# Mixture-of-experts tail: expert hidden products interleaved with the top-k rounds, all gated activations kept, second-layer weights loaded once, PSUM banks rotated

A Trainium2 kernel in raw Bass, reviewed for correctness before it was run.

## The reference

~~~python
import numpy as np
import jax
import jax.numpy as jnp
def _softmax(x, axis=-1):
    return jax.nn.softmax(x, axis=axis)
def _gelu(x):
    return jax.nn.gelu(x, approximate=True)
def _silu(x):
    return jax.nn.silu(x)
def _sigmoid(x):
    return jax.nn.sigmoid(x)
def _layernorm(x, axis=-1, eps=1e-05):
    m = jnp.mean(x, axis=axis, keepdims=True)
    v = jnp.var(x, axis=axis, keepdims=True)
    return (x - m) / jnp.sqrt(v + eps)
def _scatter_add(tgt, idx, src, axis=0):
    return tgt.at[idx].add(src)
def _segment_sum(src, seg, n):
    return jax.ops.segment_sum(src, seg, n)
kernel_name = 'mk_decoder_postln_d1_seqx_r8_7327cc'
def setup_inputs(seed: int=0):
    np.random.seed(seed)
    _w = jnp.asarray
    def _rec_inputs():
        import jax
        import jax.numpy as jnp
        _rk = jax.random.key(seed)
        x = -0.000929 + 1 * jax.random.normal(jax.random.fold_in(_rk, 1), (4, 256, 128), jnp.float32)
        _lenS = 256 - jax.random.randint(jax.random.fold_in(_rk, 7), (4,), 0, max(1, 256 // 4) + 1, jnp.int32)
        _lenS2 = 1601 - jax.random.randint(jax.random.fold_in(_rk, 8), (4,), 0, max(1, 1601 // 4) + 1, jnp.int32)
        _ctx_1024P = jax.random.normal(jax.random.fold_in(_rk, 11), (4, 16, 128), jnp.float32)
        _ctx_1024c = jax.random.dirichlet(jax.random.fold_in(_rk, 511), 0.3 * jnp.ones((16,), jnp.float32), (4, 1601))
        _ctx_1024t = jnp.einsum('bsk,bkd->bsd', _ctx_1024c, _ctx_1024P)
        _ctx_1024t = _ctx_1024t * jax.lax.rsqrt(jnp.mean(jnp.square(_ctx_1024t)) + 1e-12) * 0.953939
        ctx_1024 = 0.000227908 + 0.99994 * (_ctx_1024t + 0.3 * jax.random.normal(jax.random.fold_in(_rk, 611), (4, 1601, 128), jnp.float32))
        fside_BxSxS2_0 = jax.random.uniform(jax.random.fold_in(_rk, 12), (4, 256, 1601), jnp.float32, 0.0, 0.999998)
        _validS = jnp.arange(256)[None, :] < _lenS[:, None]
        _validS2 = jnp.arange(1601)[None, :] < _lenS2[:, None]
        _causal = jnp.tril(jnp.ones((256, 256), dtype=bool))
        mask_Bx1x1xS2_ff0 = jnp.where(jnp.ones((4, 1, 1, 1601), dtype=bool), 0.0, -1000000000.0).astype(jnp.float32)
        return (x, ctx_1024, fside_BxSxS2_0, mask_Bx1x1xS2_ff0)
    x, ctx_1024, fside_BxSxS2_0, mask_Bx1x1xS2_ff0 = _rec_inputs()
    def _L0_attn_setup():
        import jax, jax.numpy as jnp
        import numpy as np
        import math
        B, T, D, H = (2, 256, 128, 16)
        DH = D // H
        def rotate_half(x):
            x1 = x[..., ::2]
            x2 = x[..., 1::2]
            return jnp.stack((-x2, x1), axis=-1).reshape(x.shape)
        key = jax.random.key(seed)
        k1, k2, k3 = jax.random.split(key, 3)
        x = jax.random.normal(k1, (B, T, D), dtype=jnp.float32)
        Wqkv = jax.random.normal(k2, (3 * D, D), dtype=jnp.float32) * (1.0 / math.sqrt(D))
        Wo = jax.random.normal(k3, (D, D), dtype=jnp.float32) * (1.0 / math.sqrt(D))
        return {'x': x, 'Wqkv': Wqkv, 'Wo': Wo}
    _L0_attn_all = _L0_attn_setup()
    _L0_attn_in = {k: v for k, v in _L0_attn_all.items() if k in ('Wqkv', 'Wo')}
    del _L0_attn_all
    def _L0_xattn_setup():
        import jax, jax.numpy as jnp
        import numpy as np
        B, F, T = (2, 64, 64)
        D, N, H = (128, 16, 64)
        K = 32
        FILT = 512
        L = 4
        EPS = 1e-06
        def _glorot(key, shape, fan_in, fan_out):
            lim = np.sqrt(6.0 / (fan_in + fan_out)).astype(np.float32)
            return jax.random.uniform(key, shape, jnp.float32, -lim, lim)
        def _norm(x):
            m = jnp.mean(x, axis=-1, keepdims=True)
            s = jnp.sqrt(jnp.mean((x - m) ** 2, axis=-1, keepdims=True))
            return (x - m) / (s + EPS)
        def _attention(x, src, dist, bias, Wq, Wk, Wv, Wo, Wth, bth, Wto, bto):
            q = jnp.einsum('bfd,dnh->bfnh', x, Wq) * H ** (-0.5)
            k = jnp.einsum('btd,dnh->btnh', src, Wk)
            v = jnp.einsum('btd,dnh->btnh', src, Wv)
            hbias = jax.nn.relu(dist[..., None] @ Wth + bth)
            qs_bias = (hbias @ Wto + bto)[..., 0]
            logits = jnp.einsum('btnh,bfnh->bnft', k, q)
            logits = logits + bias + qs_bias[:, None]
            w = jax.nn.softmax(logits, axis=-1)
            out = jnp.einsum('bnft,btnh->bfnh', w, v)
            return jnp.einsum('bfnh,nhd->bfd', out, Wo)
        key = jax.random.key(seed)
        ks = jax.random.split(key, 18)
        inp = {'decoder_inputs': jax.random.normal(ks[0], (B, F, D), jnp.float32), 'encoder_outputs': jax.random.normal(ks[1], (B, T, D), jnp.float32), 'decoder_times_dist': jax.random.uniform(ks[2], (B, F, F), jnp.float32), 'decoder_encoder_times_dist': jax.random.uniform(ks[3], (B, F, T), jnp.float32), 'dec_self_attn_bias': jnp.zeros((B, 1, 1, F), jnp.float32), 'enc_dec_attn_bias': jnp.zeros((B, 1, 1, T), jnp.float32), 'Wq': _glorot(ks[4], (L, D, N, H), D, D), 'Wk': _glorot(ks[5], (L, D, N, H), D, D), 'Wv': _glorot(ks[6], (L, D, N, H), D, D), 'Wo': _glorot(ks[7], (L, N, H, D), D, D), 'Wth': _glorot(ks[8], (L, 1, K), 1, K), 'bth': jnp.zeros((L, K), jnp.float32), 'Wto': _glorot(ks[9], (L, K, 1), K, 1), 'bto': jnp.zeros((L, 1), jnp.float32), 'Wf1': _glorot(ks[10], (L, D, FILT), D, FILT), 'bf1': jnp.zeros((L, FILT), jnp.float32), 'Wf2': _glorot(ks[11], (L, FILT, D), FILT, D), 'bf2': jnp.zeros((L, D), jnp.float32)}
        return inp
    _L0_xattn_all = _L0_xattn_setup()
    _L0_xattn_in = {k: v for k, v in _L0_xattn_all.items() if k in ('Wq', 'Wk', 'Wv', 'Wo', 'Wth', 'bth', 'Wto', 'bto', 'Wf1', 'bf1', 'Wf2', 'bf2')}
    del _L0_xattn_all
    def _L0_ffn_setup():
        import jax, jax.numpy as jnp
        import numpy as np
        B, T, C, H, E = (4, 256, 128, 256, 8)
        CAPACITY_FACTOR = 1.0
        key = jax.random.key(seed)
        ks = jax.random.split(key, 5)
        scale = 0.02
        return {'x': jax.random.normal(ks[0], (B, T, C), dtype=jnp.float32), 'Wg': jax.random.normal(ks[1], (E, C), dtype=jnp.float32) * scale, 'W1': jax.random.normal(ks[2], (E, H, C), dtype=jnp.float32) * scale, 'W2': jax.random.normal(ks[3], (E, C, H), dtype=jnp.float32) * scale, 'W3': jax.random.normal(ks[4], (E, H, C), dtype=jnp.float32) * scale}
    _L0_ffn_all = _L0_ffn_setup()
    _L0_ffn_in = {k: v for k, v in _L0_ffn_all.items() if k in ('Wg', 'W1', 'W2', 'W3')}
    del _L0_ffn_all
    return {'x': x, 'ctx_1024': ctx_1024, 'fside_BxSxS2_0': fside_BxSxS2_0, 'mask_Bx1x1xS2_ff0': mask_Bx1x1xS2_ff0, 'L0_attn_Wqkv': _L0_attn_in['Wqkv'], 'L0_attn_Wo': _L0_attn_in['Wo'], 'L0_xattn_Wq': _L0_xattn_in['Wq'], 'L0_xattn_Wk': _L0_xattn_in['Wk'], 'L0_xattn_Wv': _L0_xattn_in['Wv'], 'L0_xattn_Wo': _L0_xattn_in['Wo'], 'L0_xattn_Wth': _L0_xattn_in['Wth'], 'L0_xattn_bth': _L0_xattn_in['bth'], 'L0_xattn_Wto': _L0_xattn_in['Wto'], 'L0_xattn_bto': _L0_xattn_in['bto'], 'L0_xattn_Wf1': _L0_xattn_in['Wf1'], 'L0_xattn_bf1': _L0_xattn_in['bf1'], 'L0_xattn_Wf2': _L0_xattn_in['Wf2'], 'L0_xattn_bf2': _L0_xattn_in['bf2'], 'L0_ffn_Wg': _L0_ffn_in['Wg'], 'L0_ffn_W1': _L0_ffn_in['W1'], 'L0_ffn_W2': _L0_ffn_in['W2'], 'L0_ffn_W3': _L0_ffn_in['W3']}
def reference(x, ctx_1024, fside_BxSxS2_0, mask_Bx1x1xS2_ff0, L0_attn_Wqkv, L0_attn_Wo, L0_xattn_Wq, L0_xattn_Wk, L0_xattn_Wv, L0_xattn_Wo, L0_xattn_Wth, L0_xattn_bth, L0_xattn_Wto, L0_xattn_bto, L0_xattn_Wf1, L0_xattn_bf1, L0_xattn_Wf2, L0_xattn_bf2, L0_ffn_Wg, L0_ffn_W1, L0_ffn_W2, L0_ffn_W3):
    import jax
    import jax.numpy as jnp
    def _L0_attn_ref(x, Wqkv, Wo):
        import jax, jax.numpy as jnp
        import numpy as np
        import math
        B, T, D, H = (2, 256, 128, 16)
        DH = D // H
        def rotate_half(x):
            x1 = x[..., ::2]
            x2 = x[..., 1::2]
            return jnp.stack((-x2, x1), axis=-1).reshape(x.shape)
        b, t, d = x.shape
        pos = jnp.arange(t, dtype=jnp.float32)
        freqs = jnp.exp(-math.log(10000.0) * jnp.arange(0, DH, 2, dtype=jnp.float32) / DH)
        angles = pos[:, None] * freqs[None, :]
        angles = jnp.repeat(angles, 2, axis=-1)
        sin = jnp.sin(angles)[None, None, :, :]
        cos = jnp.cos(angles)[None, None, :, :]
        qkv = x @ Wqkv.T
        q, k, v = jnp.split(qkv, 3, axis=-1)
        q = q.reshape(b, t, H, DH).transpose(0, 2, 1, 3)
        k = k.reshape(b, t, H, DH).transpose(0, 2, 1, 3)
        v = v.reshape(b, t, H, DH).transpose(0, 2, 1, 3)
        q = cos * q + rotate_half(q) * sin
        k = cos * k + rotate_half(k) * sin
        scores = jnp.einsum('bhqd,bhkd->bhqk', q, k) / math.sqrt(DH)
        causal = jnp.tril(jnp.ones((t, t), dtype=bool))
        scores = jnp.where(causal, scores, -jnp.inf)
        attn = jax.nn.softmax(scores, axis=-1)
        out = jnp.einsum('bhqk,bhkd->bhqd', attn, v)
        out = out.transpose(0, 2, 1, 3).reshape(b, t, d)
        return out @ Wo.T
    def _L0_xattn_ref(decoder_inputs, encoder_outputs, decoder_times_dist, decoder_encoder_times_dist, dec_self_attn_bias, enc_dec_attn_bias, Wq, Wk, Wv, Wo, Wth, bth, Wto, bto, Wf1, bf1, Wf2, bf2):
        import jax, jax.numpy as jnp
        import numpy as np
        B, F, T = (2, 64, 64)
        D, N, H = (128, 16, 64)
        K = 32
        FILT = 512
        L = 4
        EPS = 1e-06
        def _glorot(key, shape, fan_in, fan_out):
            lim = np.sqrt(6.0 / (fan_in + fan_out)).astype(np.float32)
            return jax.random.uniform(key, shape, jnp.float32, -lim, lim)
        def _norm(x):
            m = jnp.mean(x, axis=-1, keepdims=True)
            s = jnp.sqrt(jnp.mean((x - m) ** 2, axis=-1, keepdims=True))
            return (x - m) / (s + EPS)
        def _attention(x, src, dist, bias, Wq, Wk, Wv, Wo, Wth, bth, Wto, bto):
            q = jnp.einsum('bfd,dnh->bfnh', x, Wq) * H ** (-0.5)
            k = jnp.einsum('btd,dnh->btnh', src, Wk)
            v = jnp.einsum('btd,dnh->btnh', src, Wv)
            hbias = jax.nn.relu(dist[..., None] @ Wth + bth)
            qs_bias = (hbias @ Wto + bto)[..., 0]
            logits = jnp.einsum('btnh,bfnh->bnft', k, q)
            logits = logits + bias + qs_bias[:, None]
            w = jax.nn.softmax(logits, axis=-1)
            out = jnp.einsum('bnft,btnh->bfnh', w, v)
            return jnp.einsum('bfnh,nhd->bfd', out, Wo)
        x = decoder_inputs
        for i in range(L):
            y = _attention(_norm(x), encoder_outputs, decoder_encoder_times_dist, enc_dec_attn_bias, Wq[i], Wk[i], Wv[i], Wo[i], Wth[i], bth[i], Wto[i], bto[i])
            x = x + y
            y = jax.nn.relu(_norm(x) @ Wf1[i] + bf1[i]) @ Wf2[i] + bf2[i]
            x = x + y
        return _norm(x)
    def _L0_ffn_ref(x, Wg, W1, W2, W3):
        import jax, jax.numpy as jnp
        import numpy as np
        B, T, C, H, E = (4, 256, 128, 256, 8)
        CAPACITY_FACTOR = 1.0
        b, t, c = x.shape
        e = Wg.shape[0]
        n = b * t
        capacity = max(1, int(CAPACITY_FACTOR * n / e))
        x_flat = x.reshape(n, c)
        scores = (x_flat @ Wg.T).T
        top_vals, token_idx = jax.lax.top_k(scores, capacity)
        token_w = jax.nn.softmax(top_vals, axis=-1)
        xg = x_flat[token_idx]
        h = jax.nn.silu(jnp.einsum('eic,ehc->eih', xg, W1)) * jnp.einsum('eic,ehc->eih', xg, W3)
        y = jnp.einsum('eih,ech->eic', h, W2) * token_w[..., None]
        out = jnp.zeros_like(x_flat).at[token_idx.reshape(-1)].add(y.reshape(-1, c))
        return out.reshape(b, t, c)
    x = _layernorm(x + _L0_attn_ref(x, L0_attn_Wqkv, L0_attn_Wo), axis=-1)
    x = _layernorm(x + _L0_xattn_ref(x, ctx_1024, fside_BxSxS2_0, fside_BxSxS2_0, mask_Bx1x1xS2_ff0, mask_Bx1x1xS2_ff0, L0_xattn_Wq, L0_xattn_Wk, L0_xattn_Wv, L0_xattn_Wo, L0_xattn_Wth, L0_xattn_bth, L0_xattn_Wto, L0_xattn_bto, L0_xattn_Wf1, L0_xattn_bf1, L0_xattn_Wf2, L0_xattn_bf2), axis=-1)
    x = _layernorm(x + _L0_ffn_ref(x, L0_ffn_Wg, L0_ffn_W1, L0_ffn_W2, L0_ffn_W3), axis=-1)
    return x
_drawn_inputs = setup_inputs
def setup_inputs(seed=0):
    import zlib
    import numpy as np
    out = dict(_drawn_inputs(seed))
    spreads = {'L0_xattn_bth': (0.0, 0.8),
     'L0_xattn_bto': (0.0, 0.8),
     'L0_xattn_bf1': (0.0, 0.1),
     'L0_xattn_bf2': (0.0, 0.1)}
    factors = {'fside_BxSxS2_0': 8.0,
     'L0_xattn_Wth': 8.0,
     'L0_xattn_Wto': 8.0,
     'L0_ffn_Wg': 8.0,
     'L0_ffn_W1': 8.0,
     'L0_ffn_W2': 8.0,
     'L0_ffn_W3': 8.0}
    for name, (base, spread) in spreads.items():
        noise = np.random.default_rng([zlib.crc32(name.encode()), seed]).standard_normal(out[name].shape)
        drawn = base * np.exp(spread * noise) if base else spread * noise
        out[name] = jnp.asarray(drawn.astype(out[name].dtype))
    for name, factor in factors.items():
        out[name] = (out[name] * factor).astype(out[name].dtype)
    return out
~~~

## The kernel before

This version passed the check below.

Parts that the change does not touch are left out, as marked.

~~~python
from contextlib import ExitStack
import concourse.bass as bass
from concourse import mybir
F32 = mybir.dt.float32
F32R = mybir.dt.float32r
ALU = mybir.AluOpType
ACT = mybir.ActivationFunctionType
P = 128
B, S, D, T = 4, 256, 128, 1601
FT = S // P
L, HEADS, HD, HID = 4, 16, 64, 32
STEPS = L * B
PAIRS = HEADS // 2
UNITS = HEADS * FT
TT = -(-T // P)
LAST = T - (TT - 1) * P
TE = T + T % 2
TG = 4
CUT = 1024
FILT, FB = 512, 4
SH, SHD, GH = 16, 8, 4
SG = SH // GH
E, EH, CAP = 8, 256, 128
TOK = B * S
TILES = TOK // P
BIG = 3.0e38
START = ["XN1", "Q0", "QK0"]
OPENING = [(None, "VO", "Q"), (None, "QK0"), ("PV",), ("PV",)]
MIDDLE = [("PV", "VO", "Q"), ("PV", "QK"), ("PV", "OT"), ("PV", "Y")]
FINAL = [("PV", "VO"), ("PV", "XN1"), ("PV", "OT", "Q"), ("PV", "Y", "QK")]
SECOND = [("PV", "VO", "Q", "XN2"), ("PV", "QK", "H0"), ("PV", "OT", "H1"), ("PV", "Y", "Y2", "Y3")]
def flat(kind):
    return [name for slot in kind for name in slot if name]
AHEAD = 2
PER_PAIR = len(flat(MIDDLE))
OPENED = len(START) + len(flat(OPENING)) + PER_PAIR
AT_FINAL = PER_PAIR * (PAIRS - 1 - AHEAD)
AT_FIRST = AT_FINAL + len(flat(FINAL))
AT_SECOND = AT_FIRST + PER_PAIR
TASKS = AT_SECOND + len(flat(SECOND))
assert TASKS % 2 == 0
FIRST_BATCH = 0
NORMS = 2
CHAIN_SA = 3 + 4
CHAIN_STEP = 2 * 4 + 1
def task_number(s, local):
    return OPENED + s * TASKS + local
def opening(emit):
    first = len(START)
    emit(0, 0, 0, OPENING, first, first % 2, first - 1)
    second = first + len(flat(OPENING))
    emit(0, 1, 1, MIDDLE, second, second % 2, first + flat(OPENING).index("QK0"))
def turn_of(s, emit, each_j):
    def one(step, p, parity, kind, local, odd, qk_local):
        emit(step, p, parity, kind, task_number(s, local), (OPENED + odd) % 2, task_number(s, qk_local))
    qk = flat(MIDDLE).index("QK")
    with each_j(0, (PAIRS - 1 - AHEAD) // 2) as j:
        for half in range(2):
            one(s, 2 * j + AHEAD + half, half, MIDDLE, 2 * PER_PAIR * j + PER_PAIR * half, PER_PAIR * half,
                2 * PER_PAIR * j + PER_PAIR * (half - 1) + qk)
    one(s, PAIRS - 2, 0, MIDDLE, AT_FINAL - PER_PAIR, AT_FINAL - PER_PAIR, AT_FINAL - 2 * PER_PAIR + qk)
# ... lines 62 to 70 left out
def weights_row(s, p):
    step, pair = (s, p) if p < PAIRS else (s + 1, p - PAIRS)
    return (step // B * PAIRS + pair) % (L * PAIRS)
def build(nc, d):
    with ExitStack() as ctx:
        def sb(name, shape):
            return ctx.enter_context(nc.sbuf_tensor(name, shape, F32))
        def sem(name):
            return ctx.enter_context(nc.semaphore(name))
        psum = ctx.enter_context(nc.psum_tensor("banks", [P, 8, 512], F32))
        ident = sb("ident", [P, P])
        half = sb("half", [P, 8])
        coef = sb("coef", [P, 2, (STEPS + 2) * HID])
        negc = sb("negc", [P, (STEPS + 2) * HID])
        nbto = sb("nbto", [P, STEPS + 2])
        xs = sb("xs", [P, B, FT, D])
        x_sa = sb("x_sa", [P, B, FT, D])
# ... lines 88 to 93 left out
        ctxT_in = sb("ctxT_in", [P, T])
        prob = sb("prob", [P, 2, T])
        probT = sb("probT", [P, 2, TT, P])
        ctxN = sb("ctxN", [P, 2, TT, P])
# ... lines 98 to 112 left out
        rinv = sb("rinv", [P, 4])
        On = sb("On", [P, 2, 4, P])
        OT = sb("OT", [P, 4, P])
        hT = sb("hT", [P, FB, S])
        bn = sb("bn", [P, TILES, 6])
        mv = sb("mv", [P, TILES, 2])
        vv = sb("vv", [P, TILES])
        sd = sb("sd", [P, TILES])
        rs = sb("rs", [P, TILES])
        def sems(*names):
            return [sem(n) for n in names]
        (const_ld, coef_ld, x_ld, xT_ld, out_st) = sems("const_ld", "coef_ld", "x_ld", "xT_ld", "out_st")
        (dist_ld, gate_ld, sa_ri, mo_n, carried) = sems("dist_ld", "gate_ld", "sa_ri", "mo_n", "carried")
        w_ld = sems("w_ld0", "w_ld1")
        (mask_ld, ctxT_ld, ctxN_ld, ffn_ld) = sems("mask_ld", "ctxT_ld", "ctxN_ld", "ffn_ld")
        (ctxT_high, ctxT_split, qk_high, x_kept) = sems("ctxT_high", "ctxT_split", "qk_high", "x_kept")
        exp_ld = sems("expert_ld0", "expert_ld1")
        (half_set, coef_neg, nmask_done, nb_copied, dve_chain, var_ready, std_ready, x_written,
         xn_done) = sems("half_set", "coef_neg", "nmask_done", "nb_copied", "dve_chain", "var_ready",
                         "std_ready", "x_written", "xn_done")
        (scores, scored, exped, turned, turn_copied, on_done, rinv_done, mm, mm_copied,
         relu_done, term_done) = sems("scores", "scored", "exped", "turned", "turn_copied",
                                      "on_done", "rinv_done", "mm", "mm_copied", "relu_done", "term_done")
        (sa_qkv, sa_rope, sa_turned, sa_qkT, sa_qm, sa_scores, sa_scored, sa_exp, sa_pT, sa_pTc,
         sa_pv, sa_on, sa_oT, sa_oTc, sa_y) = sems(
            "sa_qkv", "sa_rope", "sa_turned", "sa_qkT", "sa_qm", "sa_scores", "sa_scored", "sa_exp", "sa_pT",
            "sa_pTc", "sa_pv", "sa_on", "sa_oT", "sa_oTc", "sa_y")
        sa_added = sem("sa_added")
        (mo_x, mo_xT, mo_xTc, mo_sc, mo_scc, mo_max, mo_e, mo_w, mo_wT, mo_wTc, mo_h, mo_sil, mo_g, mo_y,
         mo_acc, out_ready) = sems(
            "mo_x", "mo_xT", "mo_xTc", "mo_sc", "mo_scc", "mo_max", "mo_e", "mo_w", "mo_wT", "mo_wTc", "mo_h",
            "mo_sil", "mo_g", "mo_y", "mo_acc", "out_ready")
        flatD1 = dist[:, 1].rearrange("p a b -> p (a b)")
        cos = flatD1[:, 0:4 * D].rearrange("p (a b) -> p a b", a=FT)
# ... lines 147 to 151 left out
        hmask = sb("hmask", [P, SH])
        flatT = probT[:, :, :, :].rearrange("p a b c -> p (a b c)")
        flatV = ctxN[:, :, :, :].rearrange("p i a b -> p (i a b)")
        qkr = flatT[:, 0:512].rearrange("p (a b) -> p a b", a=2)
        rot1 = flatT[:, 512:1024].rearrange("p (a b) -> p a b", a=2)
        rot2 = flatT[:, 1024:1536].rearrange("p (a b) -> p a b", a=2)
        qkT = flatT[:, 1536:2048].rearrange("p (a b) -> p a b", a=2)
        o_sa = flatT[:, 2048:2304].rearrange("p (a b) -> p a b", a=2)
        oT_sa = flatT[:, 2304:2560]
        v_sa = flatT[:, 2560:3072].rearrange("p (i a b) -> p i a b", i=2, a=FT)
        qm = flatV[:, 0:2048].rearrange("p (i a b) -> p i a b", i=2, a=GH)
        s_sa = prob[:, :, 0:1536].rearrange("p i (a b) -> p i a b", a=GH)
        pT_sa = nb_cur[:, 0, 0:1536].rearrange("p (a b) -> p a b", a=GH)
        nm_sa = sb("nm_sa", [P, 2, 2, GH])
        rs_sa = sb("rs_sa", [P, 2, 2, GH])
        ri_sa = sb("ri_sa", [P, 2, GH])
        flatR = relu[:, :, :, :].rearrange("p a b c -> p (a b c)")
        flatD = dist[:, :, :, :].rearrange("p a b c -> p (a b c)")
        x2T = flatR[:, 0:1024]
        sil = flatR[:, 1024:3072].rearrange("p (a b) -> p a b", a=2)
        gat = flatR[:, 3072:5120].rearrange("p (a b) -> p a b", a=2)
        x2 = flatD[:, 0:1024].rearrange("p (a b) -> p a b", a=TILES)
        acc = flatD[:, 1024:2048].rearrange("p (a b) -> p a b", a=TILES)
        wexp = flatD[:, 2048:3584].rearrange("p (a b) -> p a b", a=2)
        wgT = flatD[:, 3584:3592]
        yout = flatD[:, 4096:5120].rearrange("p (a b) -> p a b", a=TILES)
        flatN = nb_next[:, :, :].rearrange("p a b -> p (a b)")
        flatC = nb_cur[:, :, :].rearrange("p a b -> p (a b)")
        sc8 = flatN[0:E, 0:1024]
        work = flatN[0:E, 1024:2048]
        ex8 = flatN[0:E, 2048:3072]
        keep = flatC[0:E, 0:1024]
        w8 = flatC[0:E, 1024:2048]
        top8 = sb("top8", [E, 8])
        sm8 = sb("sm8", [E, 4])
        tick = sb("tick", [P, 1])
        wT = sb("wT", [P, TILES, E])
        x_tiles = d["x"].rearrange("b (t p) d -> p b t d", p=P)
        f_tiles = d["fside"].rearrange("b (t p) k -> b p t k", p=P)
        def tiles_of(g):
            return range(4 * g, min(4 * g + 4, TT))
        def rows_of(t):
            return P if t < TT - 1 else LAST
        block = ctx.enter_context(nc.Block())
        def apart(eng):
            eng.sem_inc(carried, 1)
        @block.sync
        def _(sp):
# ... lines 200 to 248 left out
            load_weights(0, 3, OPENED - PER_PAIR + flat(MIDDLE).index("VO"), 1)
            with sp.Fori(0, STEPS) as s:
                starts = [PER_PAIR * i for i in range(PAIRS - AHEAD)] + [AT_FIRST, AT_SECOND]
                for i, at in enumerate(starts):
                    name = FINAL if at == AT_FINAL else SECOND if at == AT_SECOND else MIDDLE
                    load_weights(s, AHEAD + i + 2, task_number(s, at + flat(name).index("VO")), i % 2)
                    if i == 0:
                        sp.wait_ge(ctxT_split, s + 1)
# ... lines 257 to 261 left out
                        load_ctxN(s + 1, (s + 1) % 2)
                    elif i == 2:
                        sp.wait_ge(relu_done, HID * (s + 1))
                        apart(sp)
                        sp.dma_start(dist[:, s % 2], f_tiles[(s + 2) % B]).then_inc(dist_ld, 16)
                    elif at == AT_FIRST:
                        sp.wait_ge(term_done, HID * (s + 2) + 3)
                        apart(sp)
                        sp.dma_start(maskb[:], d["mask"][(s + 3) % B].to_broadcast([P, T])).then_inc(mask_ld, 16)
                sp.wait_ge(x_written, B + s + 1)
                apart(sp)
                load_ffn(s + 1)
            sp.wait_ge(mo_x, 1)
            sp.dma_start(wgT, d["wgT"]).then_inc(gate_ld, 16)
            for e in range(2):
                sp.dma_start(wexp[:, e], d["wexp"][e]).then_inc(exp_ld[e], 16)
            for e in range(2, E):
                sp.wait_ge(mo_y, 2 * (e - 1))
                sp.dma_start(wexp[:, e % 2], d["wexp"][e]).then_inc(exp_ld[e % 2], 16)
            sp.wait_ge(out_ready, 1)
            sp.dma_start(d["out"].rearrange("b (t p) d -> p (b t) d", p=P), yout).then_inc(out_st, 16)
            sp.wait_ge(out_st, 16)
            sp.wait_ge(ctxT_ld, 16 * (STEPS + 1))
            sp.wait_ge(ctxN_ld, 16 * 2 * (STEPS + 1))
            sp.wait_ge(ffn_ld, 16 * 4 * (STEPS + 1))
            for ld in w_ld:
                sp.wait_ge(ld, 16 * (STEPS * PAIRS // 2 + 2))
            sp.wait_ge(mask_ld, 16 * (STEPS + 3))
        @block.gpsimd
        def _(pool):
            nc.gpsimd.memset(ctxT[:, :, :, T:TE], 0.0)
            nc.gpsimd.memset(half[:], 0.5).then_inc(half_set, 1)
            pool.wait_ge(half_set, 1)
            def root(n, width):
# ... lines 296 to 307 left out
            split_ctxT(0, 0)
            with pool.Fori(0, STEPS) as s:
                pool.wait_ge(scores, 2 * UNITS * s + 2)
                split_ctxT(s + 1, (s + 1) % 2)
                for i in range(NORMS):
                    root(B + 1 + NORMS * s + i, FT)
            for n in range(3):
                root(B + 1 + NORMS * STEPS + n, TILES)
        @block.tensor
        def _(pe):
            mat = nc.tensor.matmul
            def turn(out, in_, k=P):
                return nc.tensor.transpose(out, in_, ident[0:k, 0:k])
            pe.wait_ge(const_ld, 16 * 7)
            def sa_project(b):
# ... lines 323 to 325 left out
                for ft in range(FT):
                    mat(psum[:, ft, 0:3 * D], sa_xT[:, ft * P:(ft + 1) * P], wqkvT, start=True, stop=True
                        ).then_inc(sa_qkv, 1)
            def sa_turn(b):
# ... lines 330 to 386 left out
            def task(kind, s, n, bank, p, parity):
                ps = psum[:, bank, :]
                pe.wait_ge(mm_copied, n + (2 if kind in ("Q0", "QK0") else 1))
                if kind[0] == "X":
                    pe.wait_ge(xn_done, 1 if isinstance(s, int) else
                               NORMS * (s + 1) if kind == "XN1" else NORMS * s + 1)
                    for ft in range(FT):
# ... lines 394 to 403 left out
                elif kind == "OT":
                    pe.wait_ge(on_done, 4 + s * UNITS + 4 * (p + 1))
                    for k in range(4):
                        last = turn(ps[:, k * P:(k + 1) * P], On[:, parity, k, :])
# ... lines 408 to 439 left out
            def unit_turn(s, u, k, groups):
                n = s * UNITS + u
                for g in groups:
                    if g == 0:
                        pe.wait_ge(exped, n + 1)
                    pe.wait_ge(turn_copied, TG * n + g + 1)
                    for i, t in enumerate(tiles_of(g)):
                        m = rows_of(t)
                        last = turn(psum[0:m, 4 + g % 2, i * P:(i + 1) * P], prob[:, k % 2, t * P:t * P + m])
                    last.then_inc(turned, 1)
            def unit_pv(s, u, k, number, bank, of_step):
                n = s * UNITS + u
                pe.wait_ge(turn_copied, TG * (n + 1) + 2)
                pe.wait_ge(mm_copied, number + 1)
                for t in range(TT):
                    m = rows_of(t)
                    last = mat(psum[:, bank, 0:P], probT[0:m, k % 2, t, :], ctxN[0:m, of_step, t, :],
                               start=(t == 0), stop=(t == TT - 1))
                last.then_inc(mm, 1)
            def pair(s, p, parity, kind, base, odd, qk_task):
                off = 0
                leads = isinstance(p, int) and p == 0
                for k in range(4):
                    u = 4 * p + k
                    if leads and k == 0:
                        pe.wait_ge(ctxT_split, s + 1)
                    unit_scores(s, u, k, parity, qk_task if k == 0 else None, s % 2)
                    if kind is not OPENING or k >= 1:
                        unit_turn(s, u - 1, (k - 1) % 4, (0, 1))
                    if kind[k][0]:
                        if leads and k == 2:
                            pe.wait_ge(ctxN_ld, 32 * (s + 1))
                        unit_pv(s, u - 2, (k - 2) % 4, base + off, 6 + (odd + off) % 2,
                                (s + 1) % 2 if leads and k < 2 else s % 2)
                        off += 1
                    if kind is not OPENING or k >= 1:
# ... lines 476 to 479 left out
            for i, name in enumerate(START):
                task(name, -1, i, 6 + i % 2, PAIRS, 0)
            opening(pair)
            with pe.Fori(0, STEPS) as s:
                turn_of(s, pair, pe.Fori)
            pe.wait_ge(mo_x, 1)
            pe.wait_ge(turn_copied, TG * (STEPS * UNITS + 4 * AHEAD - 1) + 2)
            for t in range(TILES):
                last = turn(psum[:, t // 4, t % 4 * P:(t % 4 + 1) * P], x2[:, t, :])
            last.then_inc(mo_xT, 1)
            pe.wait_ge(mo_xTc, 1)
            pe.wait_ge(gate_ld, 16)
            for c in range(2):
                last = mat(psum[0:E, 2 + c, :], wgT, x2T[:, c * 512:(c + 1) * 512], start=True, stop=True)
            last.then_inc(mo_sc, 1)
            for e in range(E):
                if e == 0:
                    pe.wait_ge(mo_scc, 1)
                pe.wait_ge(exp_ld[e % 2], 16 * (e // 2 + 1))
                for hh in range(2):
                    for c in range(2):
                        i = 4 * e + 2 * hh + c
                        if i >= 2:
                            pe.wait_ge(mo_g, i - 1)
                        for a in range(2):
                            last = mat(psum[:, 2 * (i % 2) + a, :],
                                       wexp[:, e % 2, a * EH + hh * P:a * EH + (hh + 1) * P],
                                       x2T[:, c * 512:(c + 1) * 512], start=True, stop=True)
                        last.then_inc(mo_h, 1)
                if e == 0:
                    pe.wait_ge(mo_w, 1)
                    for t in range(TILES):
                        last = turn(psum[:, 6, t * E:(t + 1) * E], w8[:, t * P:(t + 1) * P], E)
                    last.then_inc(mo_wT, 1)
                pe.wait_ge(mo_g, 4 * (e + 1))
                for c in range(2):
                    if e >= 1:
                        pe.wait_ge(mo_acc, 2 * (e - 1) + c + 1)
                    for i in range(4):
                        t = 4 * c + i
                        for hh in range(2):
                            last = mat(psum[:, 4 + c, i * P:(i + 1) * P], gat[:, hh, t * P:(t + 1) * P],
                                       wexp[:, e % 2, 2 * EH + hh * P:2 * EH + (hh + 1) * P],
                                       start=(hh == 0), stop=(hh == 1))
                    last.then_inc(mo_y, 1)
        @block.scalar
        def _(act):
            fun = nc.scalar.activation
            def bias_relu(n, buf, slot):
                act.wait_ge(term_done, n + 1)
                fun(relu[:, buf], slot, ACT.Relu, bias=coef[:, 1, bass.ds(n, 1)],
                    scale=coef[:, 0, bass.ds(n, 1)]).then_inc(relu_done, 1)
            act.wait_ge(coef_ld, 16 * 4)
            act.wait_ge(dist_ld, 16)
            def sa_exps(b, g):
                for h in range(GH):
                    for a in range(2):
                        act.wait_ge(sa_scored, 2 * GH * (b * SG + g) + 2 * h + a + 1)
                        part = s_sa[:, g % 2, h, 0:P] if a == 0 else s_sa[:, g % 2, h, P:3 * P]
                        last = fun(part, part, ACT.Exp, scale=-1.0, bias=nm_sa[:, g % 2, a, h:h + 1],
                                   accum_out=rs_sa[:, g % 2, a, h:h + 1])
                    last.then_inc(sa_exp, 1)
            def sa_batch(b, more):
                for g in range(SG):
# ... lines 544 to 546 left out
                    for h in range(GH):
                        act.wait_ge(sa_pT, GH * group + h + 1)
                        fun(pT_sa[:, h, :], psum[:, 4 + h % 2, 0:3 * P], ACT.Copy).then_inc(sa_pTc, 1)
                    last = g == SG - 1 and not more
                    if not last:
                        bias_relu(2 * (group + 1), 0, dist[:, 0])
                    if g == SG - 1 and more:
                        sa_exps(b + 1, 0)
                    if not last:
# ... lines 556 to 559 left out
            with act.Fori(0, B - 1) as b:
                sa_batch(b, True)
            sa_batch(B - 1, False)
            def unit_exp(s, u, k):
                n = s * UNITS + u
                act.wait_ge(scored, 2 * n + 4)
                fun(prob[:, k % 2, :], prob[:, k % 2, :], ACT.Exp, scale=-1.0, bias=nm[:, k:k + 1],
                    accum_out=rsum[:, k:k + 1]).then_inc(exped, 1)
            def unit_copy(s, u, k, groups):
                n = s * UNITS + u
                for g in groups:
                    act.wait_ge(turned, TG * (n + 2) + g + 1)
# ... lines 572 to 574 left out
                    m = rows_of(ts[-1])
                    fun(probT[0:m, k % 2, ts[0]:ts[-1] + 1, :],
                        psum[0:m, 4 + g % 2, 0:len(ts) * P].rearrange("p (t q) -> p t q", q=P), ACT.Copy
                        ).then_inc(turn_copied, 1)
            def pair(s, p, parity, kind, base, odd, qk_task):
                if isinstance(p, int) and p == 0:
                    act.wait_ge(dist_ld, 16 * (s + 2))
                for k in range(4):
                    u = 4 * p + k
                    turned_before = kind is not OPENING or k >= 1
                    bias_relu((s + 1) * HID + u, k % 2, dist[:, (s + 1) % 2])
                    if turned_before:
                        unit_copy(s, u - 1, (k - 1) % 4, (0, 1))
                    unit_exp(s, u, k)
                    if turned_before:
                        unit_copy(s, u - 1, (k - 1) % 4, (2, 3))
            opening(pair)
            with act.Fori(0, STEPS) as s:
                turn_of(s, pair, act.Fori)
            act.wait_ge(mo_max, 1)
            fun(ex8, sc8, ACT.Exp, bias=sm8[:, 0:1]).then_inc(mo_e, 1)
            for i in range(4 * E):
                act.wait_ge(mo_h, i + 1)
                if i >= 2:
                    act.wait_ge(mo_g, i - 1)
                fun(sil[:, i % 2, 0:512], psum[:, 2 * (i % 2), :], ACT.Silu).then_inc(mo_sil, 1)
        @block.vector
        def _(dve):
            v = nc.vector
            chain = {"base": 0, "n": 0}
            def link(ins):
                chain["n"] += 1
                ins.then_inc(dve_chain, 1)
                dve.wait_ge(dve_chain, chain["base"] + chain["n"])
            def norm(n, src, width, before, after, out, done):
                for t in range(width):
                    last = v.bn_stats(bn[:, t, :], src(t))
                link(last)
                apart(dve)
                for t in range(width):
                    last = v.bn_aggr(mv[:, t, :], bn[:, t, :])
                link(last)
                v.tensor_scalar(vv[:, 0:width], mv[:, 0:width, 1], before, None, ALU.add).then_inc(var_ready, 1)
                dve.wait_ge(std_ready, n + 1)
                link(v.tensor_scalar(rs[:, 0:width], sd[:, 0:width], after, None, ALU.add))
                link(v.reciprocal(rs[:, 0:width], rs[:, 0:width]))
                for t in range(width):
                    last = v.tensor_scalar(out(t), src(t), mv[:, t, 0:1], rs[:, t:t + 1], ALU.subtract, ALU.mult)
                last.then_inc(done, 1)
            def bias_term(n, buf, first, tiles=range(FT), out=nb_next):
# ... lines 625 to 627 left out
                for ft in tiles:
                    start = maskb[:, :] if first else nb_next[:, ft, :]
                    last = v.scalar_tensor_tensor(out=out[:, ft, :], in0=relu[:, buf, ft, :],
                                                  scalar=negc[:, bass.ds(n, 1)], in1=start,
                                                  op0=ALU.mult, op1=ALU.add)
                if FT - 1 in tiles:
                    last.then_inc(term_done, 1)
            v.memset(q_sb[:], 0.0)
            dve.wait_ge(coef_ld, 16 * 4)
            v.tensor_scalar(negc[:], negc[:], -1.0, None, ALU.mult)
            link(v.tensor_scalar(nbto[:], nbto[:], -1.0, None, ALU.mult))
            dve.wait_ge(mask_ld, 16)
            for ft in range(FT):
                last = v.tensor_scalar(nb_next[:, ft, :], maskb[:], -1.0, nbto[:, 0:1], ALU.mult, ALU.add)
            last.then_inc(nmask_done, 1)
            dve.wait_ge(nmask_done, 1)
# ... lines 644 to 655 left out
            def sa_mask_queries(g):
                for h in range(GH):
                    v.tensor_scalar(qm[:, g % 2, h, :], qkT[:, 0, :], hmask[:, g * GH + h:g * GH + h + 1], None,
                                    ALU.mult).then_inc(sa_qm, 1)
            def sa_mask_scores(b, g):
                for h in range(GH):
# ... lines 662 to 674 left out
            def sa_batch(b, more):
                chain["base"], chain["n"] = after_front + b * CHAIN_SA, 0
                for g in range(SG):
# ... lines 678 to 690 left out
                    v.tensor_tensor(o_sa[:, :, g * GH * SHD:(g + 1) * GH * SHD].rearrange("p a (h c) -> p a h c", c=SHD),
                                    psum[:, 7, 0:2 * GH * SHD].rearrange("p (a h c) -> p a h c", a=2, c=SHD),
                                    ri_sa[:].rearrange("p a (h o) -> p a h o", o=1).to_broadcast([P, 2, GH, SHD]),
                                    ALU.mult).then_inc(sa_on, 1)
                if more:
                    sa_first_group(b + 1)
# ... lines 697 to 745 left out
            def unit_add(s, u, k):
                n = s * UNITS + u
                dve.wait_ge(turned, TG * (n + 1))
                for c, (lo, hi) in enumerate(((0, CUT), (CUT, T))):
# ... lines 750 to 753 left out
                    v.tensor_tensor_reduce(
                        out=prob[:, k % 2, lo:hi],
                        in0=psum[:, 2 * c:2 * c + 2, :].rearrange("p a b -> p (a b)")[:, 0:hi - lo],
                        in1=nb_cur[:, k % 2, lo:hi], scale=1.0, scalar=BIG if c == 0 else nmA[:, k:k + 1],
                        op0=ALU.add, op1=ALU.min, accum_out=(nmA if c == 0 else nm)[:, k:k + 1]).then_inc(scored, 1)
            def unit_norm(s, u, k, number, bank, parity):
                n = s * UNITS + u
# ... lines 761 to 772 left out
            def pair(s, p, parity, kind, base, odd, qk_task):
# ... lines 774 to 777 left out
                for k in range(4):
                    u = 4 * p + k
                    unit_add(s, u, k)
                    term = ((s + 1) * HID + u, k % 2, leads and k == 0)
                    out = nb_cur if kind is FINAL and k == 3 else nb_next
                    bias_term(*term, [0], out)
                    if kind is FINAL and k == 0:
                        dve.wait_ge(x_written, s + 2)
                        norm(B + 1 + NORMS * s, lambda t: xs[:, (s + 1) % B, t, :], FT, 0.0, 1e-6,
                             lambda t: xn[:, t, :], xn_done)
                    if kind is SECOND and k == 0:
                        dve.wait_ge(mm_copied, base + 2)
                        norm(B + NORMS * s, lambda t: xcur[:, t, :], FT, 0.0, 1e-6, lambda t: xn[:, t, :], xn_done)
                        dve.wait_ge(ffn_ld, 16 * 4 * s)
                        link(v.tensor_tensor(xmid[:], xcur[:],
                                             bf2[:].rearrange("p (o c) -> p o c", o=1).to_broadcast([P, FT, D]),
                                             ALU.add))
                    for name in kind[k]:
                        if name == "PV":
                            unit_norm(s, u - 2, (k - 2) % 4, base + off, 6 + (odd + off) % 2,
                                      parity if k >= 2 else 1 - parity)
                        elif name:
                            copy(name, s, base + off, 6 + (odd + off) % 2, *pair_of(name, p, parity))
                        off += 1 if name else 0
                    bias_term(*term, [1], out)
            chain["base"], chain["n"] = after_sa, 0
# ... lines 804 to 809 left out
            for i, name in enumerate(START):
                copy(name, -1, i, 6 + i % 2, PAIRS, 0)
            opening(pair)
            after_opening = after_sa + chain["n"]
            with dve.Fori(0, STEPS) as s:
                chain["base"], chain["n"] = after_opening + s * CHAIN_STEP, 0
                turn_of(s, pair, dve.Fori)
                chain_step = chain["n"]
            assert chain_step == CHAIN_STEP, chain_step
            chain["base"], chain["n"] = after_opening + STEPS * CHAIN_STEP, 0
            first = B + 1 + NORMS * STEPS
            dve.wait_ge(x_written, B + STEPS)
            dve.wait_ge(dist_ld, 16 * (STEPS + 2))
            dve.wait_ge(relu_done, HID * (STEPS + 1) + 4 * AHEAD)
            dve.wait_ge(x_kept, 1)
            norm(first, lambda t: xs[:, t // FT, t % FT, :], TILES, 0.0, 1e-6, lambda t: x2[:, t, :], mo_n)
            dve.wait_ge(mo_n, 1)
            link(v.tensor_tensor(acc.rearrange("p t d -> p (t d)"), x2.rearrange("p t d -> p (t d)"),
                                 x_sa[:].rearrange("p b t d -> p (b t d)"), ALU.add))
            norm(first + 1, lambda t: acc[:, t, :], TILES, 1e-5, 0.0, lambda t: x2[:, t, :], mo_x)
            dve.wait_ge(mo_x, 1)
            link(v.tensor_copy(acc, x2))
            dve.wait_ge(mo_xT, 1)
            v.tensor_copy(x2T, psum[:, 0:2, :].rearrange("p a b -> p (a b)")).then_inc(mo_xTc, 1)
            dve.wait_ge(mo_sc, 1)
            v.tensor_copy(sc8, psum[0:E, 2:4, :].rearrange("p a b -> p (a b)"))
            link(v.tensor_copy(work, psum[0:E, 2:4, :].rearrange("p a b -> p (a b)")))
            for r in range(CAP // 8):
                link(v.max(top8[:], work))
                if r == 0:
                    v.tensor_scalar(sm8[:, 0:1], top8[:, 0:1], -1.0, None, ALU.mult).then_inc(mo_max, 1)
                    v.memset(tick[:], 0.0).then_inc(mo_scc, 1)
                link(v.match_replace(out=work, in_to_replace=top8[:], in_values=work, imm_value=-BIG))
            link(v.tensor_tensor(keep, work, sc8, ALU.not_equal))
            dve.wait_ge(mo_e, 1)
            link(v.tensor_tensor_reduce(out=w8, in0=ex8, in1=keep, scale=1.0, scalar=0.0, op0=ALU.mult,
                                        op1=ALU.add, accum_out=sm8[:, 1:2]))
            link(v.reciprocal(sm8[:, 2:3], sm8[:, 1:2]))
            v.tensor_scalar(w8, w8, sm8[:, 2:3], None, ALU.mult).then_inc(mo_w, 1)
            def gate(i):
                hh, c = i // 2 % 2, i % 2
                dve.wait_ge(mo_sil, i + 1)
                if i >= 4 and i % 4 == 0:
                    dve.wait_ge(mo_y, 2 * (i // 4))
                v.tensor_tensor(gat[:, hh, c * 512:(c + 1) * 512], sil[:, i % 2, 0:512],
                                psum[:, 2 * (i % 2) + 1, :], ALU.mult).then_inc(mo_g, 1)
            for e in range(E):
                for i in range(4):
                    gate(4 * e + i)
                if e == 0:
                    dve.wait_ge(mo_wT, 1)
                    link(v.tensor_copy(wT[:], psum[:, 6, 0:TILES * E].rearrange("p (t e) -> p t e", e=E)))
                else:
                    dve.wait_ge(mo_acc, 2 * e)
                for c in range(2):
                    dve.wait_ge(mo_y, 2 * e + c + 1)
                    for i in range(4):
                        t = 4 * c + i
                        last = v.scalar_tensor_tensor(out=acc[:, t, :], in0=psum[:, 4 + c, i * P:(i + 1) * P],
                                                      scalar=wT[:, t, e:e + 1], in1=acc[:, t, :],
                                                      op0=ALU.mult, op1=ALU.add)
                    last.then_inc(mo_acc, 1)
            dve.wait_ge(mo_acc, 2 * E)
            norm(first + 2, lambda t: acc[:, t, :], TILES, 1e-5, 0.0, lambda t: yout[:, t, :], out_ready)
def kernel(**inputs):
    import numpy as np
    import concourse.bacc as bacc
    from concourse.bass_utils import run_bass_kernel_spmd as run
    def f(name):
        return np.ascontiguousarray(inputs[name])
    x, ctx = f("x"), f("ctx_1024")
    Wq, Wk, Wv, Wo = (f("L0_xattn_W" + c) for c in "qkvo")
    by_pair = lambda w: w.reshape(L, D, PAIRS, P).transpose(0, 2, 1, 3)
    turned = lambda w: w.reshape(L, D, PAIRS, P).transpose(0, 2, 3, 1)
# ... lines 884 to 886 left out
    wpair = np.concatenate([by_pair(Wq), turned(Wk), turned(Wv), wo_apart.reshape(L, PAIRS, P, 2 * D)], axis=3)
    steps = [s // B % L for s in range(STEPS + 2)]
    W1, W3, W2 = f("L0_ffn_W1"), f("L0_ffn_W3"), f("L0_ffn_W2")
    W2T = W2.transpose(0, 2, 1).reshape(E, 2, P, D).transpose(0, 2, 1, 3).reshape(E, P, 2 * D)
# ... lines 891 to 893 left out
    sign = np.tile(np.array([-1.0, 1.0], np.float32), SHD // 2)
    wide = lambda a: np.tile(a.astype(np.float32), (1, 2 * SH)).reshape(FT, P, 2 * D).transpose(1, 0, 2)
# ... lines 896 to 898 left out
    arrays = {
# ... lines 900 to 908 left out
        "bf1": f("L0_xattn_bf1").reshape(L, FB, P).transpose(0, 2, 1), "bf2": f("L0_xattn_bf2").reshape(L, 1, D),
        "wgT": f("L0_ffn_Wg").T,
        "wexp": np.concatenate([W1.transpose(0, 2, 1), W3.transpose(0, 2, 1), W2T], axis=2),
        "ident": np.eye(P, dtype=np.float32), "hmask": hmask.astype(np.float32), "cmask": cmask,
        "cos": wide(np.cos(angle)), "sin": wide(np.sin(angle) * sign),
# ... lines 914 to 916 left out
    d = {n: nc.dram_tensor("in_" + n, a.shape, F32, kind="ExternalInput").ap() for n, a in arrays.items()}
    d["out"] = nc.dram_tensor("out", (B, S, D), F32, kind="ExternalOutput").ap()
# ... lines 919 to 921 left out
~~~

## The change

The change overlaps the expert up-projections with the vector engine's sixteen top-k rounds, which previously ran before any gating. The tensor engine produces all 32 hidden chunks through four rotating bank pairs, the scalar engine applies Silu, and the vector engine gates two chunks per round. The gated activations of all eight experts are kept in sixteen 1024-column buffers cut from tensors that the decoder loop no longer needs. The second-layer weights arrive in one load, and the down-projections then run back to back over two bank pairs.

~~~diff
--- before.py
+++ after.py
@@ -39,8 +39,9 @@
 AT_SECOND = AT_FIRST + PER_PAIR
 TASKS = AT_SECOND + len(flat(SECOND))
 assert TASKS % 2 == 0
 FIRST_BATCH = 0
+HBANKS = (4, 6, 0, 2)
 NORMS = 2
 CHAIN_SA = 3 + 4
 CHAIN_STEP = 2 * 4 + 1
 def task_number(s, local):
@@ -126,8 +127,9 @@
         w_ld = sems("w_ld0", "w_ld1")
         (mask_ld, ctxT_ld, ctxN_ld, ffn_ld) = sems("mask_ld", "ctxT_ld", "ctxN_ld", "ffn_ld")
         (ctxT_high, ctxT_split, qk_high, x_kept) = sems("ctxT_high", "ctxT_split", "qk_high", "x_kept")
         exp_ld = sems("expert_ld0", "expert_ld1")
+        w2_ld = sem("w2_ld")
         (half_set, coef_neg, nmask_done, nb_copied, dve_chain, var_ready, std_ready, x_written,
          xn_done) = sems("half_set", "coef_neg", "nmask_done", "nb_copied", "dve_chain", "var_ready",
                          "std_ready", "x_written", "xn_done")
         (scores, scored, exped, turned, turn_copied, on_done, rinv_done, mm, mm_copied,
@@ -166,23 +168,26 @@
         rs_sa = sb("rs_sa", [P, 2, 2, GH])
         ri_sa = sb("ri_sa", [P, 2, GH])
         flatR = relu[:, :, :, :].rearrange("p a b c -> p (a b c)")
         flatD = dist[:, :, :, :].rearrange("p a b c -> p (a b c)")
-        x2T = flatR[:, 0:1024]
-        sil = flatR[:, 1024:3072].rearrange("p (a b) -> p a b", a=2)
-        gat = flatR[:, 3072:5120].rearrange("p (a b) -> p a b", a=2)
-        x2 = flatD[:, 0:1024].rearrange("p (a b) -> p a b", a=TILES)
-        acc = flatD[:, 1024:2048].rearrange("p (a b) -> p a b", a=TILES)
-        wexp = flatD[:, 2048:3584].rearrange("p (a b) -> p a b", a=2)
-        wgT = flatD[:, 3584:3592]
-        yout = flatD[:, 4096:5120].rearrange("p (a b) -> p a b", a=TILES)
+        x2T = flatR[:, 0:TOK]
+        sil = flatR[:, TOK:2 * TOK].rearrange("p (a b) -> p a b", a=2)
+        x2 = flatD[:, 0:TOK].rearrange("p (a b) -> p a b", a=TILES)
+        yout = x2
+        acc = flatD[:, TOK:2 * TOK].rearrange("p (a b) -> p a b", a=TILES)
+        w13 = flatD[:, 2 * TOK:2 * TOK + 4 * EH].rearrange("p (a b) -> p a b", a=2)
+        wgT = flatD[:, 3 * TOK:3 * TOK + E]
+        w2 = flatD[:, 4 * TOK:4 * TOK + E * EH].rearrange("p (a b) -> p a b", a=E)
         flatN = nb_next[:, :, :].rearrange("p a b -> p (a b)")
         flatC = nb_cur[:, :, :].rearrange("p a b -> p (a b)")
-        sc8 = flatN[0:E, 0:1024]
-        work = flatN[0:E, 1024:2048]
-        ex8 = flatN[0:E, 2048:3072]
-        keep = flatC[0:E, 0:1024]
-        w8 = flatC[0:E, 1024:2048]
+        flatP = prob[:, :, :].rearrange("p a b -> p (a b)")
+        rooms = ((flatR, 2, 6), (flatP, 0, 3), (flatT, 0, 3), (flatV, 0, 3), (flatC, 0, 3))
+        gat = [room[:, i * TOK:(i + 1) * TOK] for room, lo, hi in rooms for i in range(lo, hi)]
+        sc8 = flatN[0:E, 0:TOK]
+        work = flatN[0:E, TOK:2 * TOK]
+        ex8 = flatN[0:E, 2 * TOK:3 * TOK]
+        keep = hT[0:E, :, :].rearrange("p a b -> p (a b)")
+        w8 = On[0:E, :, :, :].rearrange("p a b c -> p (a b c)")
         top8 = sb("top8", [E, 8])
         sm8 = sb("sm8", [E, 4])
         tick = sb("tick", [P, 1])
         wT = sb("wT", [P, TILES, E])
@@ -273,12 +278,13 @@
                 load_ffn(s + 1)
             sp.wait_ge(mo_x, 1)
             sp.dma_start(wgT, d["wgT"]).then_inc(gate_ld, 16)
             for e in range(2):
-                sp.dma_start(wexp[:, e], d["wexp"][e]).then_inc(exp_ld[e], 16)
+                sp.dma_start(w13[:, e], d["wexp"][e, :, 0:2 * EH]).then_inc(exp_ld[e], 16)
+            sp.dma_start(w2, d["wexp"][:, :, 2 * EH:3 * EH].rearrange("e p c -> p e c")).then_inc(w2_ld, 16)
             for e in range(2, E):
-                sp.wait_ge(mo_y, 2 * (e - 1))
-                sp.dma_start(wexp[:, e % 2], d["wexp"][e]).then_inc(exp_ld[e % 2], 16)
+                sp.wait_ge(mo_h, 4 * (e - 1))
+                sp.dma_start(w13[:, e % 2], d["wexp"][e, :, 0:2 * EH]).then_inc(exp_ld[e % 2], 16)
             sp.wait_ge(out_ready, 1)
             sp.dma_start(d["out"].rearrange("b (t p) d -> p (b t) d", p=P), yout).then_inc(out_st, 16)
             sp.wait_ge(out_st, 16)
             sp.wait_ge(ctxT_ld, 16 * (STEPS + 1))
@@ -491,36 +497,35 @@
             pe.wait_ge(gate_ld, 16)
             for c in range(2):
                 last = mat(psum[0:E, 2 + c, :], wgT, x2T[:, c * 512:(c + 1) * 512], start=True, stop=True)
             last.then_inc(mo_sc, 1)
+            for i in range(4 * E):
+                e, hh, c = i // 4, i // 2 % 2, i % 2
+                if i % 4 == 0:
+                    pe.wait_ge(exp_ld[e % 2], 16 * (e // 2 + 1))
+                if i == 2:
+                    pe.wait_ge(mo_scc, 1)
+                if i >= 4:
+                    pe.wait_ge(mo_g, i - 3)
+                for a in range(2):
+                    last = mat(psum[:, HBANKS[i % 4] + a, :], w13[:, e % 2, a * EH + hh * P:a * EH + (hh + 1) * P],
+                               x2T[:, c * 512:(c + 1) * 512], start=True, stop=True)
+                last.then_inc(mo_h, 1)
+            pe.wait_ge(mo_g, 4 * E)
+            pe.wait_ge(mo_w, 1)
+            for t in range(TILES):
+                last = turn(psum[:, 6, t * E:(t + 1) * E], w8[:, t * P:(t + 1) * P], E)
+            last.then_inc(mo_wT, 1)
+            pe.wait_ge(w2_ld, 16)
             for e in range(E):
-                if e == 0:
-                    pe.wait_ge(mo_scc, 1)
-                pe.wait_ge(exp_ld[e % 2], 16 * (e // 2 + 1))
-                for hh in range(2):
-                    for c in range(2):
-                        i = 4 * e + 2 * hh + c
-                        if i >= 2:
-                            pe.wait_ge(mo_g, i - 1)
-                        for a in range(2):
-                            last = mat(psum[:, 2 * (i % 2) + a, :],
-                                       wexp[:, e % 2, a * EH + hh * P:a * EH + (hh + 1) * P],
-                                       x2T[:, c * 512:(c + 1) * 512], start=True, stop=True)
-                        last.then_inc(mo_h, 1)
-                if e == 0:
-                    pe.wait_ge(mo_w, 1)
-                    for t in range(TILES):
-                        last = turn(psum[:, 6, t * E:(t + 1) * E], w8[:, t * P:(t + 1) * P], E)
-                    last.then_inc(mo_wT, 1)
-                pe.wait_ge(mo_g, 4 * (e + 1))
                 for c in range(2):
-                    if e >= 1:
-                        pe.wait_ge(mo_acc, 2 * (e - 1) + c + 1)
+                    if e >= 2:
+                        pe.wait_ge(mo_acc, 2 * (e - 2) + c + 1)
                     for i in range(4):
                         t = 4 * c + i
                         for hh in range(2):
-                            last = mat(psum[:, 4 + c, i * P:(i + 1) * P], gat[:, hh, t * P:(t + 1) * P],
-                                       wexp[:, e % 2, 2 * EH + hh * P:2 * EH + (hh + 1) * P],
+                            last = mat(psum[:, 2 * (e % 2) + c, i * P:(i + 1) * P],
+                                       gat[2 * e + hh][:, t * P:(t + 1) * P], w2[:, e, hh * P:(hh + 1) * P],
                                        start=(hh == 0), stop=(hh == 1))
                     last.then_inc(mo_y, 1)
         @block.scalar
         def _(act):
@@ -596,9 +601,9 @@
             for i in range(4 * E):
                 act.wait_ge(mo_h, i + 1)
                 if i >= 2:
                     act.wait_ge(mo_g, i - 1)
-                fun(sil[:, i % 2, 0:512], psum[:, 2 * (i % 2), :], ACT.Silu).then_inc(mo_sil, 1)
+                fun(sil[:, i % 2, :], psum[:, HBANKS[i % 4], :], ACT.Silu).then_inc(mo_sil, 1)
         @block.vector
         def _(dve):
             v = nc.vector
             chain = {"base": 0, "n": 0}
@@ -821,8 +826,9 @@
             dve.wait_ge(x_written, B + STEPS)
             dve.wait_ge(dist_ld, 16 * (STEPS + 2))
             dve.wait_ge(relu_done, HID * (STEPS + 1) + 4 * AHEAD)
             dve.wait_ge(x_kept, 1)
+            dve.wait_ge(exped, STEPS * UNITS + 4 * AHEAD)
             norm(first, lambda t: xs[:, t // FT, t % FT, :], TILES, 0.0, 1e-6, lambda t: x2[:, t, :], mo_n)
             dve.wait_ge(mo_n, 1)
             link(v.tensor_tensor(acc.rearrange("p t d -> p (t d)"), x2.rearrange("p t d -> p (t d)"),
                                  x_sa[:].rearrange("p b t d -> p (b t d)"), ALU.add))
@@ -833,40 +839,36 @@
             v.tensor_copy(x2T, psum[:, 0:2, :].rearrange("p a b -> p (a b)")).then_inc(mo_xTc, 1)
             dve.wait_ge(mo_sc, 1)
             v.tensor_copy(sc8, psum[0:E, 2:4, :].rearrange("p a b -> p (a b)"))
             link(v.tensor_copy(work, psum[0:E, 2:4, :].rearrange("p a b -> p (a b)")))
+            def gate(i):
+                dve.wait_ge(mo_sil, i + 1)
+                v.tensor_tensor(gat[i // 2][:, i % 2 * 512:(i % 2 + 1) * 512], sil[:, i % 2, :],
+                                psum[:, HBANKS[i % 4] + 1, :], ALU.mult).then_inc(mo_g, 1)
             for r in range(CAP // 8):
                 link(v.max(top8[:], work))
                 if r == 0:
                     v.tensor_scalar(sm8[:, 0:1], top8[:, 0:1], -1.0, None, ALU.mult).then_inc(mo_max, 1)
                     v.memset(tick[:], 0.0).then_inc(mo_scc, 1)
+                gate(2 * r)
                 link(v.match_replace(out=work, in_to_replace=top8[:], in_values=work, imm_value=-BIG))
+                gate(2 * r + 1)
             link(v.tensor_tensor(keep, work, sc8, ALU.not_equal))
             dve.wait_ge(mo_e, 1)
             link(v.tensor_tensor_reduce(out=w8, in0=ex8, in1=keep, scale=1.0, scalar=0.0, op0=ALU.mult,
                                         op1=ALU.add, accum_out=sm8[:, 1:2]))
             link(v.reciprocal(sm8[:, 2:3], sm8[:, 1:2]))
             v.tensor_scalar(w8, w8, sm8[:, 2:3], None, ALU.mult).then_inc(mo_w, 1)
-            def gate(i):
-                hh, c = i // 2 % 2, i % 2
-                dve.wait_ge(mo_sil, i + 1)
-                if i >= 4 and i % 4 == 0:
-                    dve.wait_ge(mo_y, 2 * (i // 4))
-                v.tensor_tensor(gat[:, hh, c * 512:(c + 1) * 512], sil[:, i % 2, 0:512],
-                                psum[:, 2 * (i % 2) + 1, :], ALU.mult).then_inc(mo_g, 1)
+            dve.wait_ge(mo_wT, 1)
+            link(v.tensor_copy(wT[:], psum[:, 6, 0:TILES * E].rearrange("p (t e) -> p t e", e=E)))
             for e in range(E):
-                for i in range(4):
-                    gate(4 * e + i)
-                if e == 0:
-                    dve.wait_ge(mo_wT, 1)
-                    link(v.tensor_copy(wT[:], psum[:, 6, 0:TILES * E].rearrange("p (t e) -> p t e", e=E)))
-                else:
+                if e >= 1:
                     dve.wait_ge(mo_acc, 2 * e)
                 for c in range(2):
                     dve.wait_ge(mo_y, 2 * e + c + 1)
                     for i in range(4):
                         t = 4 * c + i
-                        last = v.scalar_tensor_tensor(out=acc[:, t, :], in0=psum[:, 4 + c, i * P:(i + 1) * P],
+                        last = v.scalar_tensor_tensor(out=acc[:, t, :], in0=psum[:, 2 * (e % 2) + c, i * P:(i + 1) * P],
                                                       scalar=wT[:, t, e:e + 1], in1=acc[:, t, :],
                                                       op0=ALU.mult, op1=ALU.add)
                     last.then_inc(mo_acc, 1)
             dve.wait_ge(mo_acc, 2 * E)
~~~

## The check

The check is the build for the chip, then a run in the instruction-level simulator with its race detector on. The run must end, and the outputs must be finite and agree with the reference within bounds. The ways it can end:

A. it passes
B. a data race: two accesses to the same memory (SBUF, PSUM or DRAM) that nothing orders, a PSUM bank conflict among them
C. a semaphore race: a wait that different increments can meet, or an increment or clear that is not ordered with a wait and can change what the wait sees
D. deadlock or hang: instructions wait on each other for ever, whether the build finds the cycle, the simulator stops, or the run times out
E. NaN or inf turns up in an output or on the way
F. wrong values: finite, but they differ from the reference by more than the check allows
G. a read of memory that was never written or still holds another tile's data, or an access out of bounds
H. the build refuses the kernel: no space, an operand or instruction that the hardware rules do not allow, or a check of the builder such as low-precision accumulation
I. the chip stops the program with an error

## The review, before the run

**Reused SBUF, the highest risk.** `rooms` yields 4+3+3+3+3 = 16 buffers, and the highest index used is `gat[2*7+1]`, which is 15. The `relu` room ends at column 6144 of 6404. `prob` and `nb_cur` end at 3072 of 3202, and `probT` and `ctxN` at 3072 of 3328. None overlaps `x2T` (0:1024), `sil` (1024:2048) or `nb_next`, which holds `sc8`, `work` and `ex8`.

Each room's earlier users:
- `prob`: the last unit is exponentiated but never transposed. The new `dve.wait_ge(exped, STEPS * UNITS + 4 * AHEAD)` equals the 8 opening units plus 32 per step. Earlier transposes reach ACT through `turned`, then DVE through `mo_sil`.
- `probT`: ACT's last copies are covered by `pe.wait_ge(turn_copied, TG * (STEPS * UNITS + 4 * AHEAD - 1) + 2)`. PV reads precede `mm`, which DVE consumed.
- `ctxN`: the final load should be met by PE's `ctxN_ld` wait of `32 * (s + 1)` in the leading pair, with step number STEPS. That gives 32*(STEPS+1), the same total SP waits for at the end. PE then reaches DVE through `mo_h` and `mo_sil`.
- `relu`: the full `relu_done` count was already waited for. `nb_cur` is read by DVE itself, and DVE's later links cover those reads.
- `hT` and `On` now hold `keep` and `w8`, 1024 columns each on 8 partitions. PE's last reads of both precede products that DVE copied out before `x_written`.

**dist region.** `w13` is 2048:3072, `wgT` 3072:3080 and `w2` 4096:6144, all disjoint from `x2` and `acc`. The loads follow `mo_x`, which follows all ACT reads of `dist` and the last `dist_ld`. `yout = x2` is rewritten only after PE's transposes (`mo_xT`) and DVE's copy into `acc`.

**PSUM banks.** Chunks 0 and 1 use banks 4–7 without waiting for `mo_scc`. ACT's copies from 4 and 5 were waited for, and DVE's reads of 6 and 7 precede `mo_x`. Chunks 2 and 3 use banks 0–3 after `mo_scc`; bank 0/1 was released by `mo_xTc`, and 2/3 by the linked copy of `work`. From chunk 4, `pe.wait_ge(mo_g, i - 3)` means gate(i−4) has finished, which itself waited for Silu(i−4). ACT reads the even bank of a pair and DVE the odd one, so neither meets PE or the other.

The router transpose uses bank 6 after `mo_g` 32. The down-projection uses banks 0–3 after the same wait. From expert 2, `mo_acc >= 2*(e-2)+c+1` frees exactly the bank being written. Each 128-column accumulation group closes before the next starts, as before.

**Progress.** In round 0 DVE raises `mo_max` and `mo_scc` before gate(0). ACT's Exp needs only `mo_max`, and PE's first two chunks need only the weight load, so gates 0 and 1 complete. ACT at chunk i needs `mo_g` i−1, already produced by gate(i−2). Sixteen rounds times two gates is 32, equal to `4 * E`. `mo_w` comes after the rounds, and PE waits for it only after issuing all 32 chunks.

**Expert loads.** `mo_h >= 4*(e-1)` is the end of expert e−2, the previous user of `w13[:, e%2]`. `exp_ld` reaches 16*(e//2+1), with one load in flight per semaphore. `w2` has its own semaphore and is issued before SP's first expert wait.

**Indices and layout.** i = 4e+2hh+c gives i//2 = 2e+hh and i%2 = c, so gate writes match PE reads. `wexp` columns are W1 (256), W3 (256) and W2T (256), matching both slices. The `w2` load is [128, 8, 256] on both sides. The gate has one PSUM and one SBUF input.

**DVE hazards and numerics.** `top8`, `work`, `sm8` and `acc` keep their links or `mo_acc` waits; gates touch none of them. Products and summation order are unchanged. `keep` and `w8` are fully written before being read.

Least trust: the `ctxN` and `probT` rooms, whose ordering is transitive through PE and ACT and partly rests on omitted code.

A 90%, B 4%, C 1%, D 1%, E 0.5%, F 1.5%, G 0.5%, H 1%, I 0.5%

Forecast: A.

## The result

The version passed the check.

## Why

The pass shows that the run ended, that the race detector reported nothing and that the outputs agreed within bounds. The lines printed above explain most of it. No run here leaves one of these waits out, so every slip named below is not run.

**Progress between the engines.** Gates now sit inside the top-k rounds. DVE raises `mo_max` and `mo_scc` in round 0 before `gate(2 * r)`, and ACT's Exp needs only `mo_max`. Sixteen rounds of two gates give 32, which is `pe.wait_ge(mo_g, 4 * E)`.

Among the older waits that had to move or go with the work are these two:
- In the code before, PE waited for `mo_w` after expert 0's four chunks. DVE raises `mo_w` after the last round, and all the gates now come before it. Had that wait stayed there, `gate(4)` would wait for chunk 4, which PE issues only after `mo_w`: a deadlock.
- SP used to reload experts on `mo_y`. It now uses `sp.wait_ge(mo_h, 4 * (e - 1))`, the end of expert e−2. With `mo_y` kept, SP would hold expert 2's load until a down-projection, while PE at chunk 8 waits for that load and issues every down-projection after chunk 31.

The second move is possible because the W2 columns left the rotating buffer for `w2`, which has its own region and semaphore.

**PSUM.** `HBANKS = (4, 6, 0, 2)` sends chunks 0 and 1 to banks 4 to 7, away from the gate scores in banks 2 and 3. `mo_scc` is awaited at `i == 2`, before chunk 3 writes those banks. The order (0, 2, 4, 6) would send chunk 1 there with no wait for DVE's score copies.

From chunk 4 on, `pe.wait_ge(mo_g, i - 3)` means that gate i−4 has finished, and that gate had waited for Silu i−4. `i - 4` would be one gate short and would let PE overwrite a pair still being read. In the down-projection, `mo_acc >= 2 * (e - 2) + c + 1` names the accumulation that last read the same bank.

**Reused SBUF.** Sixteen buffers are cut from five tensors, and index `2 * e + hh` ends at 15. They end inside their tensors and stay clear of `x2T`, `sil` and `nb_next`.

`nb_cur` supplies `gat[13]` to `gat[15]`. The old `keep` and `w8` occupied what are now `gat[13]` and `gat[14]`. They are written after the last gate, so leaving them there would have replaced eight partitions of data for experts 6 and 7. The semaphores would still order those writes, so the result would be wrong values. Moving them to `hT` and `On` avoids this: PE's earlier reads of both precede its `mo_xT` increment in program order, and DVE waits for `mo_xT` before it writes either.

For `prob`, the last unit is exponentiated but no transpose waits on it. The added wait, `STEPS * UNITS + 4 * AHEAD`, counts 32 units per step plus 8 from the opening.

**Not settled.** The evidence does not show whether the `exped` wait is needed, since `mo_sil` comes later on the same engine. Part of the order for `ctxN` and for `nb_cur` rests on lines left out. No timing is shown, so any gain is unknown.

## On a chip

The Trainium skill's PSUM page ("PSUM — Partial Sum Buffer") says that two engines in one bank and quadrant at once raise an error, while different banks run clean. The code keeps ACT on the even bank of a pair, DVE on the odd one, and PE off both until the gate is done. Accuracy of Silu and Exp on the chip, and the real speed of the interleaving, are not run.

## The review in hindsight

The forecast was right. The deciding steps were the counts: `mo_g, i - 3` read as gate i−4 finished, 16 × 2 gates = 32, `mo_h >= 4*(e-1)` as the end of expert e−2, and the walk through round 0 showing that gates 0 and 1 need nothing produced later. The value of the `exped` wait was also worked out from the loop counts.

Two places could have been tighter. The review checked that `hT` and `On` were free, but did not say why `keep` and `w8` had to leave `nb_cur`. Mapping `gat[13]` to `gat[15]` onto it would have shown the overlap that the move avoids. The order for these two also leaned on `x_written`, whose increment lies in left-out lines. DVE's wait for `mo_xT`, which follows every earlier PE read in PE's program order, gives it from printed code.

Naming the `ctxN` and `probT` rooms as least trusted was fair, since part of their order passes through omitted code.

## What to carry to other kernels

When work is interleaved across engines, check every wait that kept its semaphore or its place: one that was safe in the old order can close a cycle in the new one. For each tensor reused as scratch, list its last readers and writers and find the wait that covers each, including a final trip whose result nobody consumes. When buffers that lived one trip now live to the end, map them against every other view of the same tensor, because a fully ordered overwrite of data still needed gives wrong values without a race. In a bank rotation, compute which earlier use each wait count names.
